# A change to a kernel

A Trainium2 kernel in raw Bass. Each change is traced through the code before it is run; then its result is given, and at the end why.

## The inputs

From the reference program:

~~~python
kernel_name = 'mk_flamingo_gated_d4_seqx_r8_8bc4fb'
~~~

The reference program's inputs, by name, type and shape:

~~~text
x: float32 [16, 128, 256]
ctx_2048: float32 [16, 128, 256]
g_xattn: float32 [4]
g_ffn: float32 [4]
L0_xattn_ssm_kernel: float32 [16, 256]
L0_xattn_D: float32 [16]
L0_ffn_router_w: float32 [64, 256]
L0_ffn_gate_up_proj: float32 [64, 128, 256]
L0_ffn_down_proj: float32 [64, 256, 64]
L0_ffn_shared_gate_w: float32 [64, 256]
L0_ffn_shared_up_w: float32 [64, 256]
L0_ffn_shared_down_w: float32 [256, 64]
L0_ffn_shared_expert_gate_w: float32 [1, 256]
L1_xattn_Wq: float32 [256, 256]
L1_xattn_Wk: float32 [256, 256]
L1_xattn_Wv: float32 [256, 256]
L1_ffn_router_w: float32 [256, 8]
L1_ffn_w1: float32 [8, 256, 1024]
L1_ffn_w2: float32 [8, 512, 256]
L1_ffn_w_gate: float32 [256, 1024]
L1_ffn_w_up: float32 [256, 1024]
L1_ffn_w_down: float32 [1024, 256]
L2_xattn_Wq: float32 [256, 256]
L2_xattn_bq: float32 [256]
L2_xattn_Wkv: float32 [256, 512]
L2_xattn_bkv: float32 [512]
L2_xattn_Wp: float32 [256, 256]
L2_xattn_bp: float32 [256]
L2_ffn_W1: float32 [1024, 256]
L2_ffn_b1: float32 [1024]
L2_ffn_W2: float32 [256, 1024]
L2_ffn_b2: float32 [256]
L2_ffn_s_act1: float32 [1]
L2_ffn_s_act2: float32 [1]
L3_ffn_w1: float32 [1024, 256]
L3_ffn_w2: float32 [256, 1024]
~~~

## The kernel

This version passes the check below. Parts that the changes do not touch are left out, as marked.

~~~python
from contextlib import ExitStack, contextmanager
import numpy as np
import concourse.bass as bass
from concourse import mybir
STOP = 8
START = 0
F32 = mybir.dt.float32
F16 = mybir.dt.float16
BF16 = mybir.dt.bfloat16
ALU = mybir.AluOpType
ACT = mybir.ActivationFunctionType
AXX = mybir.AxisListType.X
P = 128
# ... lines 14 to 16 left out
T = NB * P
# ... lines 18 to 22 left out
    def sb(n, shape, dt=F32):
        return ctx.enter_context(nc.sbuf_tensor(n, shape, dt))
# ... lines 25 to 92 left out
def long_convolution(nc, sh, sems, ctx_flip, ctxT_flip, ssm_pad, ssm_D):
    NH, HD = 16, 8
    W = D + P
    HG = 2
    NG = NH // HG
    R = 3 * HD
    with ExitStack() as ctx:
        def sb(n, shape, dt=F32):
            return ctx.enter_context(nc.sbuf_tensor("conv_" + n, shape, dt))
# ... lines 102 to 124 left out
        with nc.Block() as block:
            @block.sync
            def _(sp):
# ... lines 128 to 137 left out
                with sp.Fori(0, NB // 2) as pair:
                    for par in range(2):
                        b = pair * 2 + par
                        sp.wait_ge(s_S, b * NG + NG)
# ... lines 142 to 153 left out
            def _(pool):
# ... lines 155 to 160 left out
                with pool.Fori(0, NB // 2) as pair:
                    for par in range(2):
                        b = pair * 2 + par
                        pool.wait_ge(s_Y, b * NG + NG)
# ... lines 165 to 169 left out
            def _(dve):
# ... lines 171 to 185 left out
                with dve.Fori(0, NB // 2) as pair:
                    for par in range(2):
                        b = pair * 2 + par
                        for g in range(NG):
                            k = b * NG + g
                            dve.wait_ge(s_S, k + 2 * NG + 1)
                            dve.wait_ge(s_Y, k + 2 * NG - 1)
                            nc.vector.tensor_tensor(A[:, g % 2, :, :], S[:, g % 2, :, 0:W],
                                                    toep[:, g * HG:(g + 1) * HG, :], ALU.mult).then_inc(s_A, 1)
                        dve.wait_ge(s_Y, b * NG + 3 * NG)
# ... lines 196 to 198 left out
            def _(pe):
                pe.sem_inc(s_S, 2 * NG)
                pe.sem_inc(s_Y, 2 * NG)
                def scores(b, par, g):
                    k = b * NG + g
                    pe.wait_ge(s_A, k + 1)
                    for i in range(HG):
                        h = g * HG + i
                        nc.tensor.matmul(S[:, g % 2, i, 0:D], kst[:, par, h, 0:P], qst[:, par, h, :], start=True, stop=True)
                        last = nc.tensor.matmul(S[:, g % 2, i, D:W], kst[:, par, h, P:D], qst[:, par, h, P:D], start=True, stop=True)
                    last.then_inc(s_S, 1)
                def values(b, par, g):
                    pe.wait_ge(s_A, b * NG + g + 3)
                    for i in range(HG):
                        h = g * HG + i
                        nc.tensor.matmul(Y[:, par, 0:D], vpad[:, par, 0, h, :], A[:, g % 2, i, 0:D], start=h == 0, stop=False)
                        last = nc.tensor.matmul(Y[:, par, P:D], vpad[:, par, 1, h, :], A[:, g % 2, i, D:W], start=False, stop=h == NH - 1)
                    last.then_inc(s_Y, 1)
                with pe.Fori(0, NB // 2) as pair:
                    for par in range(2):
                        b = pair * 2 + par
                        pe.wait_ge(s_stack[par], pair * 96 + 96)
                        scores(b, par, 0)
                        pe.wait_ge(s_vpad, b * 2 + 2)
                        pe.wait_ge(s_res, b + 1)
                        for g in range(NG):
                            if g + 1 < NG:
                                scores(b, par, g + 1)
                            values(b, par, g)
# ... lines 228 to 248 left out
    def transposes(self, slot, par):
        return self.TP[:, slot, par, 0:2 * KT * P].rearrange("p (a k c) -> p a k c", a=2, k=KT)
# ... lines 251 to 329 left out
class ExpertWeights:
    def __init__(self, nc, ctx, sh, m, w, name):
# ... lines 332 to 334 left out
        self.s_hi, self.s_lo = (nc.alloc_semaphore(name=f"{name}_{x}") for x in ("hi", "lo"))
# ... lines 336 to 359 left out
def route(nc, sh, m, hT, load, router, weights_T, name):
    NE = m.experts
    NR = 65 if m is MOE0 else NE
    NL = NE + 8
    first, rest_of = range(0, load.n // 3), range(load.n // 3, load.n)
    with ExitStack() as ctx:
        def sb(n, shape, dt=F32):
            return ctx.enter_context(nc.sbuf_tensor(f"{name}_{n}", shape, dt))
        def sem(n):
            return nc.alloc_semaphore(name=f"{name}_{n}")
        rw = sb("rw", [P, KT, NR])
        rwp = sb("rwp", [P, 2, KT, NR], F16)
# ... lines 372 to 388 left out
        with nc.Block() as block:
# ... lines 390 to 410 left out
            def _(pe):
# ... lines 412 to 414 left out
                with pe.Fori(0, NB) as t:
                    i = 0
                    for a, b in PRODUCTS:
                        for k in range(KT):
                            last = nc.tensor.matmul(LP[:, bass.ds(t, 1), 0:NR], sh.hT[:, a, k, bass.ds(t * P, P)], rwp[:, b, k, :],
# ... lines 420 to 467 left out
def experts(nc, sems, sh, m, weights_T, gate, name):
# ... lines 469 to 472 left out
    with ExitStack() as ctx:
        def sb(n, shape, dt=F32):
            return ctx.enter_context(nc.sbuf_tensor(f"{name}_{n}", shape, dt))
# ... lines 476 to 483 left out
        G = ctx.enter_context(nc.psum_tensor(name + "_G", [P, 2, CT], F32))
        U = ctx.enter_context(nc.psum_tensor(name + "_U", [P, 2, CT], F32))
        O = ctx.enter_context(nc.psum_tensor(name + "_O", [P, CT // P, D], F32))
        s_wb, s_G, s_U, s_sg, s_t1, s_a, s_hi, s_lo, s_O = map(sems2, ("wb", "G", "U", "sg", "t1", "a", "hi", "lo", "O"))
        s_res = nc.alloc_semaphore(name=name + "_res")
# ... lines 489 to 495 left out
        with nc.Block() as block:
# ... lines 497 to 506 left out
            def _(act):
                def step(f, u, n):
# ... lines 509 to 511 left out
                    act.wait_ge(s_O[u], n + 1)
# ... lines 513 to 518 left out
            def _(dve):
# ... lines 520 to 533 left out
                with dve.Fori(0, NC) as c:
                    steps(dve, c, step)
                    u = (NF - 1) % 2
                    dve.wait_ge(s_O[u], (c + 1) * uses[u] + 1)
# ... lines 538 to 541 left out
            def _(pe):
# ... lines 543 to 552 left out
                def down(f, u, n):
# ... lines 554 to 559 left out
                    last.then_inc(s_O[u], 1)
                pe.sem_inc(s_O[0], 1)
                pe.sem_inc(s_O[1], 1)
# ... lines 563 to 581 left out
class LoadSplit:
    def __init__(self, nc, ctx, items, name):
        self.nc, self.items = nc, items
        self.s_load = [nc.alloc_semaphore(name=f"{name}_load{i}") for i in range(len(items))]
        self.s_hi = nc.alloc_semaphore(name=name + "_hi")
# ... lines 587 to 592 left out
            act.wait_ge(s_load, 16)
            self.nc.scalar.activation(dst[:, 0, :], stage[:, :], ACT.Copy).then_inc(self.s_hi, 1)
    def vector(self, dve):
        for i, (stage, (dst, _)) in enumerate(zip(self.stages, self.items)):
            dve.wait_ge(self.s_hi, i + 1)
            self.nc.vector.tensor_tensor(dst[:, 1, :], stage[:, :], dst[:, 0, :], ALU.subtract)
    def tensor(self, pe):
        pass
def rms_attention(nc, sems, sh, ctxT, weights, gate):
    NH, HD = 32, 8
    SLOT = 32
    GH = P // SLOT
    NG = NH // GH
    HE = HD + 1
    with ExitStack() as ctx:
        def sb(n, shape, dt=F32):
            return ctx.enter_context(nc.sbuf_tensor("rms_" + n, shape, dt))
        def sem(n):
            return nc.alloc_semaphore(name="rms_" + n)
        qk = sb("qk", [P, NB, 2, NH, HD])
        vf = sb("vf", [P, NB, NH, HD])
        vx = sb("vx", [P, NB, NH, 2, HE], F16)
        ss = sb("ss", [P, NB, 2 * NH])
        rs = sb("rs", [P, NB, 2 * NH])
        with ExitStack() as inner:
            cT = inner.enter_context(nc.sbuf_tensor("rms_cT", [P, 2, KT * T], F16))
            wq, wk, wv = (inner.enter_context(nc.sbuf_tensor(f"rms_{x}", [P, 2, KT * D], F16)) for x in ("wq", "wk", "wv"))
            with ExitStack() as head:
                norm = Layernorm(nc, head, sh, "rms_ln")
                items = [(cT, ctxT), (wq, weights["q"]), (wk, weights["k"]), (wv, weights["v"])]
                run(nc, Transposed(nc, head, sh, "rms_hT", norm), LoadSplit(nc, head, items, "rms_load"))
            sq = inner.enter_context(nc.sbuf_tensor("rms_sq", [P, 2, 2 * D], F32))
            QK = inner.enter_context(nc.psum_tensor("rms_QK", [P, 2, 2, D], F32))
            V = inner.enter_context(nc.psum_tensor("rms_V", [P, 2, 512], F32))
            s_mm, s_sq, s_ev, s_v, s_qk = map(sem, ("mm", "sq", "red", "v", "qk"))
            with nc.Block() as block:
                @block.tensor
                def _(pe):
                    with pe.Fori(0, NB // 2) as pair:
                        for par in range(2):
                            t = pair * 2 + par
                            pe.wait_ge(s_v, t + 1)
                            pe.wait_ge(s_qk, t + 1)
                            for out, x, w in ((QK[:, par, 0, :], None, wq), (QK[:, par, 1, :], cT, wk), (V[:, par, 0:D], cT, wv)):
                                i = 0
                                for a, b in PRODUCTS:
                                    for k in range(KT):
                                        lhs = sh.hT[:, a, k, bass.ds(t * P, P)] if x is None else x[:, a, bass.ds(t * P + k * T, P)]
                                        last = nc.tensor.matmul(out, lhs, w[:, b, k * D:(k + 1) * D], start=i == 0, stop=i == 5)
                                        i += 1
                            last.then_inc(s_mm, 1)
                @block.scalar
                def _(act):
                    act.sem_inc(s_v, 2)
                    with act.Fori(0, NB // 2) as pair:
                        for par in range(2):
                            t = pair * 2 + par
                            act.wait_ge(s_qk, t + 3)
                            act.wait_ge(s_ev, t + 1)
                            nc.scalar.activation(sq[:, par, :], qk[:, t, :, :, :].rearrange("p s h d -> p (s h d)"), ACT.Square).then_inc(s_sq, 1)
                            act.wait_ge(s_mm, t + 1)
                            nc.scalar.activation(vf[:, t, :, :], V[:, par, 0:D].rearrange("p (h d) -> p h d", d=HD),
                                                 ACT.Copy).then_inc(s_v, 1)
                @block.vector
                def _(dve):
                    dve.sem_inc(s_ev, 2)
                    dve.sem_inc(s_qk, 2)
                    with dve.Fori(0, NB // 2) as pair:
                        for par in range(2):
                            t = pair * 2 + par
                            dve.wait_ge(s_mm, t + 1)
                            copy_indexed(nc, qk[:, t, :, :, :], QK[:, par, :, :]).then_inc(s_qk, 1)
                            dve.wait_ge(s_sq, t + 1)
                            nc.vector.reduce_sum(ss[:, t, :], sq[:, par, :].rearrange("p (g d) -> p g d", d=HD),
                                                 axis=AXX).then_inc(s_ev, 1)
        s_root, s_rs = sem("root"), sem("rs")
        eps6 = sb("eps6", [P, 1])
        s_eps = sem("eps")
        s_n = sem("n")
        qs = sb("qs", [P, 2, NH, SLOT], F16)
# ... lines 673 to 680 stand in the diff
        on = sb("on", [P, 2, NH, HD])
        NR = 4
        TQ = ctx.enter_context(nc.psum_tensor("rms_TQ", [P, NG, P], F16))
        TK = ctx.enter_context(nc.psum_tensor("rms_TK", [P, NG, P], F16))
        S = ctx.enter_context(nc.psum_tensor("rms_S", [P, 2, 2, NG // 2, P], F32))
        O = ctx.enter_context(nc.psum_tensor("rms_O", [P, 2, 512], F32))
        s_hi, s_lo, s_TQ, s_TK, s_qT, s_kT, s_S, s_E, s_El, s_vh, s_vl, s_O, s_osum, s_inv, s_on, s_res = map(sem, (
            "hi", "lo", "TQ", "TK", "qT", "kT", "S", "E", "El", "vh", "vl", "O", "osum", "inv", "on", "res"))
        with nc.Block() as block:
            @block.tensor
# ... lines 691 to 697 stand in the diff
                        pe.wait_ge(read, t + 1)
                        for g in range(NG):
                            last = nc.tensor.transpose(out[:, g, :], st[:, par, g * GH:(g + 1) * GH, :].rearrange("p h s -> p (h s)"), sh.identh[:, :])
                        last.then_inc(done, 1)
                def scores(t, par, r):
                    if r == 0:
                        pe.wait_ge(s_qT, t + 2)
                        pe.wait_ge(s_kT, t + 2)
                    pe.wait_ge(s_E, t * NR + r + 1)
                    for i in range(NG // 2):
                        for jj in range(2):
                            g, j = r // 2 * (NG // 2) + i, r % 2 * 2 + jj
                            last = nc.tensor.matmul(S[:, r % 2, jj, i, :], kT[j * SLOT:(j + 1) * SLOT, par, g, :],
                                                    qT[j * SLOT:(j + 1) * SLOT, par, g, :], start=True, stop=True,
                                                    skip_group_check=True)
                    last.then_inc(s_S, 1)
                def values(t, par, r):
                    if r == 0:
                        pe.wait_ge(s_osum, t + 1)
                    pe.wait_ge(s_El, t * NR + r + 1)
                    for i in range(NG // 2):
# ... lines 719 to 742 stand in the diff
                tile(NB - 2, 0, False)
                tile(NB - 1, 1, True)
            @block.scalar
            def _(act):
                act.sem_inc(s_E, 2)
                act.sem_inc(s_qT, 1)
                nc.scalar.activation(vx[:, :, :, 0, 0:HD], vf[:, :, :, :], ACT.Copy).then_inc(s_vh, 1)
                act.wait_ge(s_eps, 1)
                nc.scalar.activation(rs[:, :, :], ss[:, :, :], ACT.Sqrt, bias=eps6[:, 0:1], scale=1.0 / HD).then_inc(s_root, 1)
                def queries(t, par):
                    act.wait_ge(s_TQ, t + 1)
                    act.wait_ge(s_S, t * NR + NR)
                    nc.scalar.activation(qT[:, par, :, :], TQ[:, :, :], ACT.Copy).then_inc(s_qT, 1)
# ... lines 756 to 772 stand in the diff
                tile(NB - 2, 0, False)
                tile(NB - 1, 1, True)
            @block.vector
            def _(dve):
                dve.sem_inc(s_kT, 1)
                dve.sem_inc(s_osum, 1)
                nc.vector.memset(lift[:, :], float(np.log(1024.0)))
                nc.vector.memset(eps6[:, :], 1e-6).then_inc(s_eps, 1)
                nc.vector.memset(vx[:, :, :, 0, HD:HE], 1.0)
                nc.vector.memset(vx[:, :, :, 1, HD:HE], 0.0)
                dve.wait_ge(s_vh, 1)
                nc.vector.tensor_tensor(vx[:, :, :, 1, 0:HD], vf[:, :, :, :], vx[:, :, :, 0, 0:HD], ALU.subtract).then_inc(s_vl, 1)
                nc.vector.memset(qs[:, :, :, :], 0.0)
                nc.vector.memset(ks[:, :, :, :], 0.0).then_inc(s_n, 1)
                dve.wait_ge(s_root, 1)
                nc.vector.reciprocal(ss[:, :, :], rs[:, :, :]).then_inc(s_rs, 1)
                dve.wait_ge(s_rs, 1)
                def stacks(t, par):
                    x = qk[:, t, :, :, :].rearrange("p s h d -> p (s h) d")
                    nc.vector.tensor_tensor(x, x, ss[:, t, :].unsqueeze(2).to_broadcast([P, 2 * NH, HD]), ALU.mult).then_inc(s_n, 1)
                    dve.wait_ge(s_n, t + 2)
                    dve.wait_ge(s_TK, t + 1)
                    for side, st, second in ((0, qs, 1), (1, ks, 2)):
                        for slot in (0, second):
                            last = copy_indexed(nc, st[:, par, :, slot * HD:(slot + 1) * HD], qk[:, t, side, :, :])
                    last.then_inc(s_hi, 1)
                    dve.wait_ge(s_hi, t + 1)
                    nc.vector.tensor_tensor(qs[:, par, :, 2 * HD:3 * HD], qk[:, t, 0, :, :], qs[:, par, :, 0:HD], ALU.subtract)
                    nc.vector.tensor_tensor(ks[:, par, :, HD:2 * HD], qk[:, t, 1, :, :], ks[:, par, :, 0:HD], ALU.subtract).then_inc(s_lo, 1)
                def output(t, par):
                    o = O[:, :, 0:16 * 2 * HE].rearrange("p b (h x) -> p b h x", x=2 * HE)
                    dve.wait_ge(s_O, t * NR + NR + 2)
                    nc.vector.tensor_copy(osum[:, :, :].rearrange("p (b h) d -> p b h d", b=2), o[:, :, :, 0:HE]).then_inc(s_on, 1)
                    dve.wait_ge(s_on, 2 * t + 1)
                    nc.vector.tensor_tensor(osum[:, :, :].rearrange("p (b h) d -> p b h d", b=2), o[:, :, :, HE:2 * HE],
                                            osum[:, :, :].rearrange("p (b h) d -> p b h d", b=2), ALU.add).then_inc(s_osum, 1)
                    dve.wait_ge(s_osum, t + 2)
                    nc.vector.reciprocal(inv[:, par, :], osum[:, :, HD]).then_inc(s_inv, 1)
                    dve.wait_ge(s_inv, t + 1)
                    nc.vector.tensor_tensor(on[:, par, :, :], osum[:, :, 0:HD], inv[:, par, :].unsqueeze(2).to_broadcast([P, NH, HD]),
                                            ALU.mult).then_inc(s_on, 1)
                    dve.wait_ge(s_on, 2 * t + 2)
                    nc.vector.scalar_tensor_tensor(out=sh.X[:, t, :], in0=on[:, par, :, :].rearrange("p h d -> p (h d)"),
                                                   scalar=gate, in1=sh.X[:, t, :], op0=ALU.mult, op1=ALU.add).then_inc(s_res, 1)
                def keys(t, par):
                    dve.wait_ge(s_TK, t + 3)
                    dve.wait_ge(s_S, t * NR + NR)
# ... lines 820 to 840 stand in the diff
                tile(NB - 2, 0, False)
                tile(NB - 1, 1, True)
MAGIC = 1.5 * 2.0 ** 23
def transpose_tiles(nc, sems, name, groups, source, target, ident):
    s_T, s_even, s_odd = (nc.alloc_semaphore(name=f"{name}_{n}") for n in ("T", "even", "odd"))
    with ExitStack() as ctx:
        TP = ctx.enter_context(nc.psum_tensor(name + "_TP", [P, 2, 4, P], F32))
        with nc.Block() as block:
            @block.scalar
            def _(act):
                act.sem_inc(s_even, 1)
                with act.Fori(0, NB // 2) as pair:
                    act.wait_ge(s_T, pair * 2 + 1)
                    nc.scalar.activation(target(pair * 2), TP[:, 0, 0:groups, :], ACT.Copy).then_inc(s_even, 1)
            @block.vector
            def _(dve):
                dve.sem_inc(s_odd, 1)
                with dve.Fori(0, NB // 2) as pair:
                    dve.wait_ge(s_T, pair * 2 + 2)
                    copy_indexed(nc, target(pair * 2 + 1), TP[:, 1, 0:groups, :]).then_inc(s_odd, 1)
            @block.tensor
            def _(pe):
                with pe.Fori(0, NB // 2) as pair:
                    for par in range(2):
                        pe.wait_ge((s_even, s_odd)[par], pair + 1)
                        for g in range(groups):
                            last = nc.tensor.matmul(TP[:, par, g, :], source(g, pair * 2 + par), ident, start=True, stop=True)
                        last.then_inc(s_T, 1)
def project(nc, sems, name, parts, weights, evacuate):
    s_mm, s_ev = (nc.alloc_semaphore(name=f"{name}_{n}") for n in ("mm", "ev"))
    with ExitStack() as ctx:
        Q = ctx.enter_context(nc.psum_tensor(name + "_Q", [P, 2, 512], F32))
        with nc.Block() as block:
            @block.tensor
            def _(pe):
                with pe.Fori(0, NB // 2) as pair:
                    for par in range(2):
                        t = pair * 2 + par
                        pe.wait_ge(s_ev, t + 1)
                        i = 0
                        for a, b in PRODUCTS:
                            for k in range(KT):
                                last = nc.tensor.matmul(Q[:, par, 0:D], parts(a, k, t), weights[:, b, k * D:(k + 1) * D],
                                                        start=i == 0, stop=i == 5)
                                i += 1
                        last.then_inc(s_mm, 1)
            @block.vector
            def _(dve):
                dve.sem_inc(s_ev, 2)
                with dve.Fori(0, NB // 2) as pair:
                    for par in range(2):
                        t = pair * 2 + par
                        dve.wait_ge(s_mm, t + 1)
                        evacuate(dve, t, Q[:, par, 0:D]).then_inc(s_ev, 1)
def quantised_attention(nc, sems, sh, a, gate):
    NH, HD = 16, 16
    SLOT = 2 * HD
    GH = P // SLOT
    NG = NH // GH
    HALF = T // 2
    KB = HALF // P
    LN255 = float(np.log(255.0))
    with ExitStack() as ctx:
        def sb(n, shape, dt=F32, where=ctx):
            return where.enter_context(nc.sbuf_tensor("qa_" + n, shape, dt))
        def sem(n):
            return nc.alloc_semaphore(name="qa_" + n)
        qT = sb("qT", [P, NG, T], F16)
        kT = sb("kT", [P, NG, T], F16)
        V = sb("V", [P, NB, D], BF16)
        neg_sq = sb("neg_sq", [P, NB, NH])
        sq = sb("sq", [P, NB, NH])
        svb = sb("svb", [P, D])
        bias = sb("bias", [P, 3, D])
        bv = sb("bv", [P, KT])
        wp = sb("wp", [P, 2, KT * D], F16)
        with ExitStack() as inner:
            cT = sb("cT", [P, 2, KT * T], F16, inner)
            wq, wk, wv = (sb(x, [P, 2, KT * D], F16, inner) for x in ("wq", "wk", "wv"))
            with ExitStack() as head:
# ... lines 921 to 942 left out
            def quantise(side):
# ... lines 944 to 973 left out
                transpose_tiles(nc, sems, "qaT" + side, NG,
# ... lines 975 to 1039 left out
        qb = sb("qb", [P, 2, NG // 2, P], F16)
# ... lines 1041 to 1050 left out
        with ExitStack() as pctx:
# ... lines 1052 to 1054 left out
            O = pctx.enter_context(nc.psum_tensor("qa_O", [P, NH * HD], F32))
# ... lines 1056 to 1065 left out
            with nc.Block() as block:
# ... lines 1067 to 1073 left out
                def _(pe):
                    pe.sem_inc(s_Sb, NH)
                    def scores(h, out, first):
                        g, j = h // GH, h % GH
                        rows = slice(j * SLOT, (j + 1) * SLOT)
                        for c in range(0, HALF, 512):
                            last = nc.tensor.matmul(out[:, c:c + 512], qb[rows, g // 2, g % 2, :],
                                                    kT[rows, g, first + c:first + c + 512], start=True, stop=True)
                        return last
                    def transposes(h, half):
                        for b in range(KB):
                            last = nc.tensor.transpose(TP[:, b, :], pb[:, h % 4, half, b, :], sh.ident16[:, :])
                        return last
                    def step(i, tile):
                        if (t := tile(1)) is not None:
                            h = (i - 1) % NH
                            pe.wait_ge(s_Eb, t * NH + h + 1)
                            scores(h, Sb, HALF).then_inc(s_Sb, 1)
# ... lines 1092 to 1096 left out
                        if (t := tile(0)) is not None:
# ... lines 1098 to 1101 left out
                            scores(h, Sa[:, h % 2, :], 0).then_inc(s_Sa, 1)
# ... lines 1103 to 1120 left out
                def _(act):
                    act.sem_inc(s_Ea, 2)
                    act.sem_inc(s_Eb, 1)
                    def exponential(t, h, half, scores):
                        return nc.scalar.activation(e16[:, h % 2, half, :], scores, ACT.Exp, bias=nb[:, h % 2:h % 2 + 1],
# ... lines 1126 to 1206 left out
def quantised_ffn(nc, sems, sh, a, gate):
# ... lines 1208 to 1210 left out
    with ExitStack() as ctx:
        def sb(n, shape, dt=F32, where=ctx):
            return where.enter_context(nc.sbuf_tensor("qf_" + n, shape, dt))
# ... lines 1214 to 1288 left out
        O = ctx.enter_context(nc.psum_tensor("qf_O", [P, 2, 2, D], F32))
        s_H, s_r, s_z, s_hq, s_O, s_res = map(sem, ("H", "r", "z", "hq", "O", "res"))
        with nc.Block() as block:
            @block.tensor
            def _(pe):
# ... lines 1294 to 1300 left out
                pe.sem_inc(s_O, 4)
                with pe.Fori(0, T // CT // 2) as pair:
                    for par in range(2):
# ... lines 1304 to 1307 left out
                        for bank in range(2):
# ... lines 1309 to 1314 left out
                            last.then_inc(s_O, 1)
# ... lines 1316 to 1327 left out
            def _(dve):
                dve.sem_inc(s_z, 2)
                dve.sem_inc(s_res, 2)
                def outputs(ch):
                    for bank in range(2):
                        dve.wait_ge(s_O, 2 * ch + bank + 5)
# ... lines 1334 to 1336 left out
                with dve.Fori(0, T // CT // 2) as pair:
                    for par in range(2):
                        ch = pair * 2 + par
                        dve.wait_ge(s_O, 2 * ch + 2)
# ... lines 1341 to 1347 left out
def causal_attention(nc, sems, sh, a, gate):
    NH, HD = 16, 16
    SLOT = 64
    NG = NH // 2
    HE = HD + 1
    SCALE = float(HD) ** -0.5
    LIFT = float(np.log(4096.0))
    with ExitStack() as ctx:
        def sb(n, shape, dt=F32):
            return ctx.enter_context(nc.sbuf_tensor("ca_" + n, shape, dt))
# ... lines 1358 to 1360 left out
        vx = sb("vx", [P, 2, NB, NH, HE], F16)
# ... lines 1362 to 1366 left out
        qT = sb("qT", [P, 2, NG, P], F16)
        kT = sb("kT", [P, 2, NG, P], F16)
# ... lines 1369 to 1371 left out
        E = sb("E", [P, 2, 8, P])
# ... lines 1373 to 1376 left out
        TQ = ctx.enter_context(nc.psum_tensor("ca_TQ", [P, NG, P], F16))
        ET = ctx.enter_context(nc.psum_tensor("ca_ET", [P, 8, P], F32))
        O = ctx.enter_context(nc.psum_tensor("ca_O", [P, 512], F32))
        s_load, s_set, s_set1, s_mask, s_vx, s_qlo, s_klo, s_hi, s_khi, s_T, s_tr, s_S, s_m, s_d, s_E, s_ET, s_eh, s_el, s_V, s_inv, s_on, s_res = map(sem, (
            "load", "set", "set1", "mask", "vx", "qlo", "klo", "hi", "khi", "T", "tr", "S", "m", "d", "E", "ET", "eh", "el", "V", "inv", "on", "res"))
# ... lines 1382 to 1388 left out
        with nc.Block() as block:
# ... lines 1390 to 1413 left out
            def _(pe):
# ... lines 1415 to 1420 left out
                def scores(t, par, r):
                    n = t * 2 + r
                    pe.wait_ge(s_d, n + 1)
                    for j in range(2):
                        nc.tensor.matmul(S[:, r, j, :, :], sh.ident16[:, :], mask[:, :, :], start=True, stop=False, skip_group_check=True)
                    for i in range(4):
                        for j in range(2):
                            rows = slice(j * SLOT, (j + 1) * SLOT)
                            last = nc.tensor.matmul(S[:, r, j, i, :], qT[rows, par, r * 4 + i, :], kT[rows, par, r * 4 + i, :],
                                                    start=False, stop=True, skip_group_check=True)
                    last.then_inc(s_S, 1)
                def transposes(t, par, side):
                    stack, ready = ((qs, s_qlo), (ks, s_klo))[side]
                    pe.wait_ge(ready, t + 1)
                    pe.wait_ge(s_tr, 2 * t + side + 1)
                    for g in range(NG):
                        last = nc.tensor.transpose(TQ[:, g, :], stack[:, par, 2 * g:2 * g + 2, :].rearrange("p h s -> p (h s)"), sh.identh[:, :])
                    last.then_inc(s_T, 1)
                def exponentials(t, r):
                    n = t * 2 + r
                    pe.wait_ge(s_E, n + 3)
                    pe.wait_ge(s_el, n + 1)
                    for i in range(8):
                        last = nc.tensor.transpose(ET[:, i, :], E[:, r, i, :], sh.ident[:, :])
                    last.then_inc(s_ET, 1)
                def values(t, r):
                    pe.wait_ge(s_el, t * 2 + r + 2)
                    if r == 0:
                        pe.wait_ge(s_res, t + 1)
                    for i in range(8):
                        h = (r * 4 + i % 4) * 2 + i // 4
                        for n, (e, v) in enumerate(PRODUCTS):
                            last = nc.tensor.matmul(O[:, h * HE:(h + 1) * HE], eT[:, r, e, i, :], vx[:, v, t, h, :],
                                                    start=n == 0, stop=n == 2, skip_group_check=True)
                    last.then_inc(s_V, 1)
                def tile(t, par, ahead):
                    exponentials(t, 0)
                    if ahead >= 1:
                        pe.wait_ge(s_tr, 2 * t + 5)
                        scores(t + 1, 1 - par, 0)
                        scores(t + 1, 1 - par, 1)
                    exponentials(t, 1)
                    values(t, 0)
                    if ahead == 2:
                        transposes(t + 2, par, 0)
                    values(t, 1)
# ... lines 1467 to 1471 left out
                for r in range(2):
                    scores(0, 0, r)
# ... lines 1474 to 1477 left out
            def _(act):
# ... lines 1479 to 1482 left out
                nc.scalar.activation(vx[:, 0, :, :, 0:HD].rearrange("p t h d -> p (t h) d"),
# ... lines 1484 to 1492 left out
                def exponentials(t):
                    for r in range(2):
                        n = t * 2 + r
                        act.wait_ge(s_d, n + 3)
                        act.wait_ge(s_ET, n + 1)
                        nc.scalar.activation(E[:, r, :, :], d[:, r, :, :, :].rearrange("p a b c -> p (a b) c"), ACT.Exp,
                                             bias=lift[:, 0:1], scale=SCALE).then_inc(s_E, 1)
                def tile(t, par, ahead):
# ... lines 1501 to 1505 left out
                    if ahead >= 1:
                        exponentials(t + 1)
# ... lines 1508 to 1510 left out
                exponentials(0)
# ... lines 1512 to 1514 left out
            def _(dve):
# ... lines 1516 to 1521 left out
                nc.vector.memset(vx[:, 0, :, :, HD:HE], 1.0)
                nc.vector.memset(vx[:, 1, :, :, HD:HE], 0.0).then_inc(s_set1, 1)
                dve.wait_ge(s_vx, 1)
                nc.vector.tensor_tensor(vx[:, 1, :, :, 0:HD].rearrange("p t h d -> p (t h) d"),
                                        cx[:, :, :].rearrange("p t (h d) -> p (t h) d", d=HD),
                                        vx[:, 0, :, :, 0:HD].rearrange("p t h d -> p (t h) d"), ALU.subtract).then_inc(s_set1, 1)
# ... lines 1528 to 1536 left out
                def output(t):
                    o = O[:, 0:NH * HE].rearrange("p (h d) -> p h d", d=HE)
# ... lines 1539 to 1568 left out
def ternary_ffn(nc, sems, sh, a, gate):
    F = 1024
    NF = F // P
    with ExitStack() as ctx:
        def sb(n, shape, dt=F32, where=ctx):
            return where.enter_context(nc.sbuf_tensor("tf_" + n, shape, dt))
# ... lines 1575 to 1653 left out
        O = ctx.enter_context(nc.psum_tensor("tf_O", [P, 2, 512], F32))
        s_H, s_h, s_g, s_c, s_gi, s_T, s_gT, s_O, s_tmp, s_res = map(sem, ("H", "h", "g", "chain2", "gi", "T", "gT", "O", "tmp", "res"))
        with nc.Block() as block:
            @block.tensor
            def _(pe):
                pe.sem_inc(s_T, 2)
                pe.sem_inc(s_O, 2)
# ... lines 1661 to 1667 left out
                def down(t, par):
# ... lines 1669 to 1677 left out
                    last.then_inc(s_O, 1)
# ... lines 1679 to 1684 left out
            def _(act):
                act.sem_inc(s_gT, 2)
                with act.Fori(0, NB // 2) as pair:
# ... lines 1688 to 1692 left out
                    for par in range(2):
                        t = pair * 2 + par
                        act.wait_ge(s_T, t + 3)
                        act.wait_ge(s_O, t + 1)
                        nc.scalar.activation(gT[:, par, :, :], TP[:, par, :, :], ACT.Copy).then_inc(s_gT, 1)
            @block.vector
            def _(dve):
# ... lines 1700 to 1702 left out
                with dve.Fori(0, NB // 2) as pair:
# ... lines 1704 to 1724 left out
                    for par in range(2):
                        t = pair * 2 + par
                        dve.wait_ge(s_O, t + 3)
# ... lines 1728 to 1740 left out
    before = nc.snapshot_sems()
# ... lines 1742 to 1843 left out
~~~

## The check

Each version is built for the chip and then run in the instruction-level simulator with its race detector on. The run must end, and the outputs must be finite and agree with the reference within bounds. A version can fail by a data race, a semaphore race, a deadlock, NaN or inf, wrong values, a read of memory that it has not written, or a refusal by the build. The simulator fills memory that was never written with NaN and refuses most reads of bytes that still belong to an earlier tile. The race detector takes semaphore waits and drains, with what follows from them, as order. Queue order serves between TensorE's matmuls and transposes, except in the row-tile case below; on another engine it does not order a compute instruction's write after an earlier compute instruction's read, whatever the distance. It also counts as data races, when nothing orders them, two engines on one PSUM bank and 32-partition quadrant, reads included; two matmuls from different row tiles of one tiling mode into one bank and quadrant; and two Pool instructions in which different Q7 cores both read or both write the same 16 partitions, the cores being counted from each operand's start partition. A wait on an engine's compute instruction covers its earlier compute instructions. Most reads of SBUF or PSUM bytes last written under another tensor's name are refused, padding included.

## Change 1, to the kernel above

~~~diff
--- before.py
+++ after.py
@@ -673,8 +673,8 @@
         ks = sb("ks", [P, 2, NH, SLOT], F16)
         qT = sb("qT", [P, 2, NG, P], F16)
         kT = sb("kT", [P, 2, NG, P], F16)
-        E = sb("E", [P, 2, 2, NG // 2, P])
-        Ep = sb("Ep", [P, 2, 2, 2, NG // 2, P], F16)
+        E = sb("E", [P, 4, 2, NG // 2, P])
+        Ep = sb("Ep", [P, 4, 2, 2, NG // 2, P], F16)
         lift = sb("lift", [P, 1])
         osum = sb("osum", [P, NH, HE])
         inv = sb("inv", [P, 2, NH])
@@ -691,7 +691,7 @@
             def _(pe):
                 pe.sem_inc(s_TK, 2)
                 pe.sem_inc(s_S, 2 * NR)
-                pe.sem_inc(s_O, 2)
+                pe.sem_inc(s_O, NR)
                 def transposes(t, par):
                     pe.wait_ge(s_lo, t + 1)
                     for side, st, out, read, done in ((0, qs, TQ, s_qT, s_TQ), (1, ks, TK, s_kT, s_TK)):
@@ -719,24 +719,24 @@
                         for jj in range(2):
                             h = (r // 2 * (NG // 2) + i) * GH + r % 2 * 2 + jj
                             out = O[:, h // 16, h % 16 * 2 * HE:(h % 16 + 1) * 2 * HE]
-                            nc.tensor.matmul(out, Ep[:, r % 2, 0, jj, i, :], vx[:, t, h, :, :].rearrange("p a d -> p (a d)"),
+                            nc.tensor.matmul(out, Ep[:, r, 0, jj, i, :], vx[:, t, h, :, :].rearrange("p a d -> p (a d)"),
                                              start=True, stop=False, skip_group_check=True)
-                            last = nc.tensor.matmul(out[:, 0:HE], Ep[:, r % 2, 1, jj, i, :], vx[:, t, h, 0, :],
+                            last = nc.tensor.matmul(out[:, 0:HE], Ep[:, r, 1, jj, i, :], vx[:, t, h, 0, :],
                                                     start=False, stop=True, skip_group_check=True)
                     last.then_inc(s_O, 1)
                 def tile(t, par, last):
-                    for r in range(1, NR):
-                        scores(t, par, r)
-                        values(t, par, r - 1) if r < NR - 1 else None
-                    if not last:
-                        transposes(t + 1, 1 - par)
-                    values(t, par, NR - 2)
-                    if not last:
-                        scores(t + 1, 1 - par, 0)
-                    values(t, par, NR - 1)
+                    for r in range(NR):
+                        if r + 2 < NR:
+                            scores(t, par, r + 2)
+                        elif not last:
+                            scores(t + 1, 1 - par, r + 2 - NR)
+                        if r == 1 and not last:
+                            transposes(t + 1, 1 - par)
+                        values(t, par, r)
                 pe.wait_ge(s_vl, 1)
                 transposes(0, 0)
                 scores(0, 0, 0)
+                scores(0, 0, 1)
                 with pe.Fori(0, NB // 2 - 1) as pair:
                     for par in range(2):
                         tile(pair * 2 + par, par, False)
@@ -756,17 +756,19 @@
                 def exponentials(t, r):
                     act.wait_ge(s_S, t * NR + r + 1 + 2 * NR)
                     act.wait_ge(s_O, t * NR + r + 1)
-                    for out in (E[:, r % 2, :, :, :], Ep[:, r % 2, 0, :, :, :]):
+                    for out in (E[:, r, :, :, :], Ep[:, r, 0, :, :, :]):
                         last = nc.scalar.activation(out, S[:, r % 2, :, :, :], ACT.Exp, bias=lift[:, 0:1], scale=float(HD) ** -0.5)
                     last.then_inc(s_E, 1)
                 def tile(t, par, last):
-                    for r in range(1, NR):
+                    for r in range(2, NR):
                         exponentials(t, r)
                     if not last:
                         queries(t + 1, 1 - par)
                         exponentials(t + 1, 0)
+                        exponentials(t + 1, 1)
                 queries(0, 0)
                 exponentials(0, 0)
+                exponentials(0, 1)
                 with act.Fori(0, NB // 2 - 1) as pair:
                     for par in range(2):
                         tile(pair * 2 + par, par, False)
@@ -820,21 +822,20 @@
                     nc.vector.tensor_copy(kT[:, par, :, :], TK[:, :, :]).then_inc(s_kT, 1)
                 def low(t, r):
                     dve.wait_ge(s_E, t * NR + r + 3)
-                    nc.vector.tensor_tensor(Ep[:, r % 2, 1, :, :, :], E[:, r % 2, :, :, :], Ep[:, r % 2, 0, :, :, :],
+                    nc.vector.tensor_tensor(Ep[:, r, 1, :, :, :], E[:, r, :, :, :], Ep[:, r, 0, :, :, :],
                                             ALU.subtract).then_inc(s_El, 1)
                 def tile(t, par, last):
+                    if not last:
+                        stacks(t + 1, 1 - par)
+                    low(t, 0)
                     low(t, 1)
                     if not last:
-                        stacks(t + 1, 1 - par)
+                        keys(t + 1, 1 - par)
                     low(t, 2)
                     low(t, 3)
-                    if not last:
-                        keys(t + 1, 1 - par)
-                        low(t + 1, 0)
                     output(t, par)
                 stacks(0, 0)
                 keys(0, 0)
-                low(0, 0)
                 with dve.Fori(0, NB // 2 - 1) as pair:
                     for par in range(2):
                         tile(pair * 2 + par, par, False)
~~~

### Trace

1. The hunks in order.
 - E and Ep: the slot dimension goes from 2 to 4.
 - PE preamble: `pe.sem_inc(s_O, 2)` becomes `pe.sem_inc(s_O, NR)`, so 4.
 - values: reads `Ep[:, r, ...]`, r in 0..3.
 - PE tile: scores now run two rounds ahead, transposes(t+1) come at r == 1, and the prologue adds scores(0,0,1).
 - ACT: exponentials write E and Ep at slot r; tile does rounds 2, 3, then queries, then rounds 0 and 1 of t+1; the prologue adds round 1.
 - DVE: low uses slot r; tile is stacks, low 0, low 1, keys, low 2, low 3, output; the prologue loses low(0,0).

2. Space. E was 2·2·4·128·4 = 8 KiB per partition and becomes 16 KiB. Ep was 8 KiB and becomes 16 KiB. The growth is 16 KiB. NB is in a left-out line, so the total of the live tensors cannot be formed. PSUM is unchanged: TQ 1 bank, TK 1, S 4, O 2, which makes 8.

3. S reuse. Let n = 4t + r. S[r % 2] is written by scores(n) and read by exponentials(n-2). scores waits `s_E, t * NR + r + 1`, and s_E starts at 2, so n-1 exponentials are complete, the last being n-2. For n = 2 it asks for 3: exponentials(0) done. For n = 4, issued in tile 0, it asks for 5: exponentials(2) done. In the other direction, s_S starts at 8 and exponentials(n) waits for n+9, which is scores(n) itself. Both directions are ordered.

4. Ep and E reuse. Slot r is rewritten by exponentials(n) after values(n-4) read it. The wait is `act.wait_ge(s_O, t * NR + r + 1)`. With an initial 4, n+1 means n-3 values complete, the last being n-4. For n = 4 it asks for 5: values(0) done. values(n-4) itself waited on s_El from low(n-4), which read E in that slot. So the new constant 4 suits this wait. low(n) writes the second half of Ep after `s_E` reaches n+3, which is exponentials(n), and so inherits the same order.

5. qT, kT and the stacks. scores(1,0) in tile 0 waits s_qT and s_kT at 3; each starts at 1, so queries(1) and keys(1) must be complete. queries(t) overwrites qT[par], last read by scores of t-2; `s_S, t * NR + NR` less the initial 8 gives 4t-4 scores, exactly through tile t-2. keys has the same wait. transposes(1) waits s_lo at 2 (stacks(1)), and s_qT, s_kT at 2 (queries(0), keys(0)), so TQ and TK have been read. stacks(t) waits s_TK at t+1, hence transposes(t-2) done. These close.

6. Could the new order deadlock? In tile 0, PE does scores 2 (needs exp 0), values 0 (needs low 0), scores 3 (exp 1), transposes(1) (stacks(1), first in the DVE tile), values 1, scores(1,0) (queries(1), keys(1)), values 2, scores(1,1) (exp 3), values 3. ACT does exp 2, exp 3, queries(1), exp 4 (scores 4, values 0), exp 5 (scores 5, values 1). DVE does stacks(1), low 0, low 1, keys(1) (transposes(1)), low 2, low 3, output(0). No item waits on a later one of its own chain. In tile 1, values(1,0) waits s_osum at 2, given by output(0), already ahead on DVE. The last tile skips the t+1 work on all three engines. No cycle is present.

7. Who else reads s_O? Its initial count rose from 2 to 4. The exponentials wait was checked in step 4. The other consumer is in output, which the diff does not touch: `dve.wait_ge(s_O, t * NR + NR + 2)`. Under the old initial count of 2, this meant 4t+4 values complete, all of tile t. Under 4 it means 4t+2 values: only values(t,0) and values(t,1).
 For t = 0: it waits for 6, which 4 + 2 reaches after values(0,1). For t = 1: it waits for 10 = 4 + 6, which is values(1,1). For the last tile, again only round 1.

8. Does another DVE wait before output(t) cover values(t,2) and values(t,3)? low(t,3) waits s_E at 4t+6, which is exponentials(t,3). That one waited only for values of index 4t-1 at most. keys(t+1) waits s_TK at t+4, from transposes(t+1), placed on PE before values(t,1), and s_S at 4t+8, long satisfied by the initial 8. s_osum, s_on and s_inv are DVE's own. Conversely, values(t,3) waits `s_El` at 4t+4, the increment of low(t,3), issued just before output. So nothing orders the copy after those matmuls.

9. What bytes are shared? For r = 2 and 3, h = (4 + i)·4 + r % 2·2 + jj, so h runs over 16..31 and `O[:, h // 16, ...]` is bank 1. output copies `o[:, :, :, 0:HE]` for both values of b, so it reads bank 1 while PE may write the same columns of it. values also has the wait `s_osum, t + 1`, but only at r == 0, and it covers output(t-1), not output(t). DVE reads and PE writes of one bank and quadrant are thus unordered in both directions. The PSUM page of the Trainium skill calls TensorE writing while VectorE reads one bank and quadrant a collision with wrong read data.

10. How would it show? At t = 0 the heads of round 3 start only after low(0,3) finishes, so the copy may also meet bank 1 columns not yet written under the name rms_O: an unwritten read or NaN is possible, depending on timing. At later tiles the stale data of the previous tile could come out. The unordered pair exists on every schedule and in every tile.

11. Remaining places. The two Exp activations write separate tensors and the increment sits on the second. Matmul operands at slot r are still [128, 128] F16 in SBUF. The accumulate pair per head in values is still back to back in its columns. No fault appears here.

12. Weighing: the slot rotation and look-ahead close, but the s_O offset in output was left at 2 against a new preload of 4. The certain fault is the unordered access to O bank 1 between PE values(t,2), values(t,3) and the two DVE reads in output. The unwritten read at t = 0 is the timing-dependent second way. A data race is the forecast.

Verdict before the run: it fails with a data race (chance of passing: 3 in 100).

### Result

The version read memory that it had not written, or went out of bounds.

~~~text
RuntimeError: Attempt to read data for psum tensor rms_O (id: 14) accessed memory that's potentially conflicting with
  - moe0_route_LP (line 385, 
~~~

## Trying a fix

Steps 7 to 10 found it. The message names rms_O (id: 14) as read while its bytes conflict with moe0_route_LP, whose own line is 385; the rest is cut. The wait in `output` must demand all NR values rounds above the preload of NR.

~~~diff
--- before.py
+++ after.py
@@ -804,5 +804,5 @@
                 def output(t, par):
                     o = O[:, :, 0:16 * 2 * HE].rearrange("p b (h x) -> p b h x", x=2 * HE)
-                    dve.wait_ge(s_O, t * NR + NR + 2)
+                    dve.wait_ge(s_O, t * NR + 2 * NR)
                     nc.vector.tensor_copy(osum[:, :, :].rearrange("p (b h) d -> p b h d", b=2), o[:, :, :, 0:HE]).then_inc(s_on, 1)
                     dve.wait_ge(s_on, 2 * t + 1)
~~~

With a preload of 4, the count 4t + 8 is reached only by values(t,3), so both reads of O follow every write of tile t. The next tile still waits on s_osum before writing O. The later wait adds no cycle: values(t,3) needs low(t,3), already issued, and scores(t+1,1) needs only exponentials(t,3). No memory is added. The remaining risk is a second fault in the reordered rounds; the printed counts show none. Chance of passing: 93 in 100.

The patched version passed the check.

The run confirms the recount of the wait and shows no second fault; the patched version was not run on a chip. The patch cures the fault. It gives up the overlap of output(t) with rounds 2 and 3 of its own tile, which was the fault, and keeps the slot rotation and the look-ahead. The other printed wait on this s_O, in exponentials, suits the new preload.

## Why change 1 failed

The deciding rule comes from the check: most reads of SBUF or PSUM bytes last written under another tensor's name are refused. Before the change the preload was 2, so `t * NR + NR + 2` stood for all four rounds of tile t, and both banks had been written. The message does not name the reader; the `tensor_copy` is the likely one, being the first read of O. A chip would be harmed: the copy could take old PSUM contents for unfinished heads.

The trace in hindsight. Steps 7 to 9 found the real cause and counted the s_O wait correctly; step 8 has two slips, named below, that do not change its conclusion. The wrong forecast comes from steps 10 and 12. Step 10 called the unwritten read "possible, depending on timing", and step 12 ranked the race first because the pair is unordered on every schedule.

The printed order already weighed the other way. values(0,3) waits for low(0,3), whose s_El increment stands just before output on DVE. After that increment PE still has 16 matmuls to run for round 3, while the copy's own wait covers no round after values(0,1). Early heads of round 3 might land, but the copy likely starts with its later ones unwritten. At t = 0 nothing had written those columns as rms_O, so the first read of the kernel meets the refusal.

Step 9's "while PE may write the same columns" is true as well: the same early copy is also unordered against those matmuls. The patched version has neither fault.

Step 8's index 4t-1 is right for the s_O wait of exponentials(t,3) alone. Its s_S wait is for scores(t,3), which PE issues after values(t,0), so the floor before low(t,3) is index 4t, still short of rounds 2 and 3. Step 8 also calls the s_S wait of keys(t+1), 4t+8, satisfied by the initial 8; that holds only at t = 0, and otherwise it also needs the 4t scores through tile t-1.

To carry over. When a semaphore's preload changes, recount every wait on it, those outside the diff included. If a read then comes too early on the first trip, ask whether its bytes were last written under that name, since the simulator may refuse the read before any race is reported.
